# A change to a kernel

A Trainium2 kernel in raw Bass. Each change is traced through the code before it is run; then its result is given, and at the end why.

## The inputs

From the reference program:

~~~python
kernel_name = 'mk_prb_d1_jaxref_r8_b80a78'
~~~

The reference program's inputs, by name, type and shape:

~~~text
L0_attn_x: float32 [2, 2048, 128]
L0_attn_W_spin: float32 [128, 128]
L0_attn_b_spin: float32 [128]
L0_attn_W_global: float32 [128, 128]
L0_attn_W_J: float32 [128, 128]
L0_attn_beta: float32 [1]
L0_ffn_Wg: float32 [16, 128]
L0_ffn_bg: float32 [16]
L0_ffn_Wgu: float32 [16, 128, 256]
L0_ffn_bgu: float32 [16, 256]
L0_ffn_Wd: float32 [16, 128, 128]
L0_ffn_bd: float32 [16, 128]
~~~

## The kernel

This version passes the check below. Parts that the changes do not touch are left out, as marked.

~~~python
from contextlib import ExitStack
import concourse.bass as bass
from concourse import mybir
F32 = mybir.dt.float32
F32R = mybir.dt.float32r
BF16 = mybir.dt.bfloat16
U32 = mybir.dt.uint32
I32 = mybir.dt.int32
ALU = mybir.AluOpType
ACT = mybir.ActivationFunctionType
AX = mybir.AxisListType
P = 128
EPS = 1e-5
LIMIT = 7.0
ALPHA = 1.702
def build(nc, x, W_spin, b_spin, W_global, W_J, beta, Wg, bg, Wgu, bgu, Wd, bd, out):
    NB, N, D = x.shape
    NE, _, F2 = Wgu.shape
    F = F2 // 2
    assert D == P and F == P and N == 2048 and NB == 2 and NE == 16
    TB = N // P
    NT = NB * TB
    CB = TB // 4
    NCH = NT // 4
    NSB = NCH
    STEPS = NSB * TB
    NSLOT_TILES = 2 * NT + NE
    NG = NSLOT_TILES // 4
    WC = F2 + D
    AC = D + NE
    SCALE = 1.0 / float(D) ** 0.5
    BIG = 3.0e38
    LAG = 2
    RING = 4
    MOE_AT = 5 * TB - 4
    x_v = x.rearrange("b (p t) d -> b p t d", p=P)
    out_v = out.rearrange("b (p t) d -> b p t d", p=P)
    slots_x = nc.dram_tensor("slots_x", [NSLOT_TILES * P, D], F32, kind="Internal").ap()
    slots_y = nc.dram_tensor("slots_y", [NSLOT_TILES * P, D], F32, kind="Internal").ap()
    b_d = nc.dram_tensor("b_d", [NE, 2 * D], F32, kind="Internal").ap()
    b_slots = nc.dram_tensor("b_slots", [2, NSLOT_TILES * D], F32, kind="Internal").ap()
    eid_d = nc.dram_tensor("eid_d", [NSLOT_TILES, 1], I32, kind="Internal").ap()
    slots_x_v = slots_x.rearrange("(s p) d -> p s d", p=P)
    slots_y_v = slots_y.rearrange("(s p) d -> p s d", p=P)
    with ExitStack() as ctx:
        def sb(name, shape, dt=F32):
            return ctx.enter_context(nc.sbuf_tensor(name, shape, dt))
        def over(*groups):
            for group in groups[:-1]:
                with ExitStack() as turn:
                    yield [turn.enter_context(nc.sbuf_tensor(*t)) for t in group]
            yield [sb(*t) for t in groups[-1]]
        def sem(name):
            return ctx.enter_context(nc.semaphore(name))
# ... lines 55 to 64 left out
        sl = sb("sl", [P, NT, AC])
        field, logit = sl[:, :, 0:D], sl[:, :, D:AC]
        (w3_st,), (ph,) = over((("w3_st", [P, 4, P], F32),), (("ph", [P, RING, 512], F32R),))
        (wg_f,), (pl,) = over((("wg_f", [NE, P], F32),), (("pl", [P, RING, 512], F32R),))
        (_, w_f), (w2,) = over((("w_pad", [P, NE, WC], F32), ("w_f", [P, NE, WC], F32)), (("w2", [P, 2, NE, WC], F32R),))
        wh, wl = w2[:, 0], w2[:, 1]
        wb = sb("wb", [P, 2, 512], F32R)
        xs = sb("xs", [P, 2, 4, D])
        oT, oT_part = sb("oT", [P, 512]), sb("oT_part", [P, 512])
        b_rows = sb("b_rows", [NSLOT_TILES, 2, D], F32R)
# ... lines 75 to 85 left out
        AE = sb("AE", [P, NB, D + 2])
# ... lines 87 to 110 left out
        b_st = th[0:NE, 0:WC]
        ohb = xs[:, 1].rearrange("p a d -> p (a d)").bitcast(BF16)[:, 0:NT * NE]
        mean_bc = wglT
        wgu0 = late[:].rearrange("p (e n) -> p e n", e=NE)
        bufs = [late[:, 512 * k:512 * k + 512] for k in range(8)]
        KEY, OH1, OH2, TOT, INC, RANK = (w.rearrange("p (t e) -> p t e", t=NT) for w in bufs[0:6])
        MASK = bufs[6].rearrange("p (e t) -> p e t", e=NE)
# ... lines 118 to 120 left out
        def slot_hl(k):
            return tuple(w[:, k].rearrange("p (a b) -> p a b", a=4) for w in (ph, pl))
        slotT = [slot_hl(0), slot_hl(1)]
        gatedT = [slot_hl(2), slot_hl(3)]
        PS = ctx.enter_context(nc.psum_tensor("PS", [P, 8, 512], F32))
        S = PS[:, 0:3]
        E = PS[:, 3]
        MX = PS[:, 4:6]
        O = PS[:, 6:8]
        T = MX
        ld_x = [sem(f"ld_x{c}") for c in range(NCH)]
        ld_w, ld_g, ld_o = sem("ld_w"), sem("ld_g"), sem("ld_o")
        ld_b, ld_e, ld_e0 = sem("ld_b"), sem("ld_e"), sem("ld_e0")
# ... lines 134 to 147 left out
        mean_in, mean_ready, o_kept = sem("mean_in"), sem("mean_ready"), sem("o_kept")
        tanh_ready, part_kept = sem("tanh_ready"), sem("part_kept")
        wfold, w_row, w_hi, w_lo = sem("wfold"), sem("w_row"), sem("w_hi"), sem("w_lo")
        b_one, bd_hi, bd_lo, bd_kept = sem("b_one"), sem("bd_hi"), sem("bd_lo"), sem("bd_kept")
        b_found, b_kept, b_in = sem("b_found"), sem("b_kept"), [sem("b_in0"), sem("b_in1")]
        eid_kept, cols_in, wb_clear = sem("eid_kept"), sem("cols_in"), sem("wb_clear")
        dlt, exp_dlt, share = sem("dlt"), sem("exp_dlt"), sem("share")
        oh_ready, routed, eid_ready, route_done = sem("oh_ready"), sem("routed"), sem("eid_ready"), sem("route_done")
        scat = [[sem(f"scat0_{q}") for q in range(4)], [sem("scat1")]]
        weights_in, w_kept, ones_in = sem("weights_in"), sem("w_kept"), sem("ones_in")
        route_dve, route_pool = sem("route_dve"), sem("route_pool")
        xg_in = [sem("xg_in0"), sem("xg_in1")]
        y_out, y_sum = [sem(f"y_out{n}") for n in range(3)], sem("y_sum")
        t_fill, t_hi, t_lo = sem("t_fill"), sem("t_hi"), sem("t_lo")
        gu_done, y_done = sem("gu_done"), sem("y_done")
        gate_ready, up_ready, ga_ready = sem("gate_ready"), sem("up_ready"), sem("ga_ready")
        th_ready, au_ready, y_ready, y_last = sem("th_ready"), sem("au_ready"), sem("y_ready"), sem("y_last")
        gat = [sem(f"gat{k}") for k in range(NSB - 1)]
        gat_half = [sem("gat_half0"), sem("gat_half1")]
        x_added, both_added, fin_ready = sem("x_added"), sem("both_added"), sem("fin_ready")
        stored = [sem(f"stored{k}") for k in range(NSB)]
        TURN_AT = {1 + 2 * i: 4 + i for i in range(4)}
        SPIN_AT = {4 + h: [(1, h)] for h in range(8)}
        GLOBAL_AT = {12: 0, 14: 1}
        COUNT_AT = {16: 0, 17: 1}
        ROW_HI_AT = {32 + c: c for c in range(CB)}
        ROW_LO_AT = {44 + c: c for c in range(CB)}
        WEIGHT_HI_AT = {20 + 2 * n: n for n in range(NE)}
        WEIGHT_LO_AT = {**{28 + n: (n,) for n in range(4)}, **{40 + n: (n,) for n in range(4, 8)},
                        **{60 + n: (8 + 2 * n, 9 + 2 * n) for n in range(4)}}
        def field_at(i):
            k, r = divmod(i - 24, TB)
            return (k, r // 2) if k >= 0 and r in (0, 2) and k != 7 else None
        def query_at(i):
            if i in (4 * TB - 1, 4 * TB + 12):
                return 6 if i == 4 * TB - 1 else None
            return i // TB + 2 if i % TB == 12 and i // TB + 2 < NSB else None
        s_order = [("T", 0), ("T", 1), ("T", 2), ("G", 0), ("T", 3), ("G", 1)]
        e_order = [("S", 0, h) for h in range(8)]
# ... lines 187 to 202 left out
        e_no = {u: n for n, u in enumerate(e_order)}
        def e_at(use):
            return O[:, 1] if use[0] == "S" and use[2] % 2 else E
        def e_before(use):
            n = e_no[use]
            odd = [use[0] == "S" and use[2] % 2 for use in e_order[:n + 1]]
            return max([m + 1 for m in range(n) if odd[m] == odd[n]], default=0)
        def mx_no(k, q):
            return k * 17 + q
        def maxima_at(j):
            return range(-(-4 * j // 3), -(-4 * (j + 1) // 3)) if j < 12 else ()
        def rows_fill(g):
            return g if isinstance(g, int) and g < 3 else 2 * g - 3
        def gated_fill(g):
            return g + NG if isinstance(g, int) and g >= NG - 3 else 2 * g + 4
        def bc(ap, shape, at):
            return ap.unsqueeze(at).broadcast_to(shape)
        def tiles4(ap):
            return ap.rearrange("p (a b) -> p a b", a=4)
        block = ctx.enter_context(nc.Block())
        @block.sync
        def _(sp):
            with nc.allow_non_contiguous_dma(reason="small vectors"):
                def load_x(c):
                    b, t = c // CB, 4 * (c % CB)
                    sp.dma_start(xn[:, 4 * c:4 * c + 4], x_v[b][:, t:t + 4]).then_inc(ld_x[c], 16)
                load_x(0)
                sp.dma_start(w3_st[:, 0], W_spin).then_inc(ld_w, 16)
                sp.dma_start(spinT[:, 0:1], b_spin.unsqueeze(1)).then_inc(ld_w, 16)
                sp.dma_start(w3_st[:, 1], W_J).then_inc(ld_w, 16)
                load_x(1)
# ... lines 234 to 243 left out
                sp.dma_start(w_f[:, :, 0:F2], Wgu.rearrange("e k n -> k e n")).then_inc(ld_e, 16)
                sp.dma_start(wgu0, Wgu[:, 0].partition_broadcast(P)).then_inc(ld_e0, 16)
                sp.dma_start(w_f[:, :, F2:WC], Wd.rearrange("e k n -> k e n")).then_inc(ld_e, 16)
                sp.wait_ge(consts, 10)
                sp.dma_start(
                    slots_x.rearrange("(p r) d -> p (r d)", p=P).rearrange("p (a n) -> p a n", n=4 * D),
                    bc(xs[:, 0].rearrange("p a d -> p (a d)"), [P, NSLOT_TILES // 4, 4 * D], 1)).then_inc(zeroed, 16)
                sp.wait_ge(b_one, 1)
                sp.wait_ge(wfold, 4)
                sp.dma_start(w_f[0:1, :, 0:F2], b_st[:, 0:F2]).then_inc(w_row, 16)
                sp.wait_ge(bd_hi, 1)
                sp.wait_ge(bd_lo, 1)
                sp.dma_start(b_d.rearrange("e (s n) -> e s n", s=2), b_rows[0:NE].bitcast(F32)).then_inc(bd_kept, 16)
                def tokens_in(k):
                    if k >= 2:
                        sp.wait_ge(x_added, k - 1)
                    sp.dma_start(xs[:, k % 2], x_v[k // CB][:, 4 * (k % CB):4 * (k % CB) + 4]).then_inc(ld_x[k], 16)
                sp.wait_ge(zeroed, 16)
                tokens_in(0)
                sp.wait_ge(e_fill, e_no["R", 1] + 1)
                tokens_in(1)
                sp.wait_ge(eid_ready, 1)
                sp.dma_start(eid_d, eid[0:NSLOT_TILES]).then_inc(eid_kept, 16)
                sp.wait_ge(eid_kept, 16)
                sp.dma_start(cols_of[:], eid_d.rearrange("(o g a) z -> o g (a z)", o=1, a=4)).then_inc(cols_in, 16)
                tokens_in(2)
                tokens_in(3)
                sp.wait_ge(b_found, 16)
                sp.dma_start(b_slots.rearrange("s (t n) -> t s n", t=NSLOT_TILES), b_rows[:].bitcast(F32)).then_inc(b_kept, 16)
                def bias_in(g, u):
                    if g >= 2:
                        sp.wait_ge(y_done, 2 * g - 2)
                    sp.dma_start(wb[0:2, u].bitcast(F32), b_slots[:, 512 * g:512 * g + 512]).then_inc(b_in[u], 16)
                sp.wait_ge(b_kept, 16)
                sp.wait_ge(wb_clear, 1)
                bias_in(0, 0)
                bias_in(1, 1)
                tokens_in(4)
                for s in scat[0]:
                    sp.wait_ge(s, 16 * NT // 4)
                sp.wait_ge(scat[1][0], 16 * NT)
                sp.wait_ge(s_fill, s_no["X", CB * TB - 1] + 1)
                for u in range(2):
                    sp.dma_start(xy[:, u], slots_x_v[:, 4 * u:4 * u + 4]).then_inc(xg_in[u], 16)
                def rows_in(g, u):
                    sp.wait_ge(t_fill, rows_fill(g) + 1)
                    sp.dma_start(xy[:, u], slots_x_v[:, 4 * g + 8:4 * g + 12]).then_inc(xg_in[u], 16)
                def results_out(n):
                    if n == NG - 2:
                        sp.wait_ge(y_last, 2)
                    elif n == NG - 1:
                        sp.wait_ge(y_last, 3)
                        sp.wait_ge(y_sum, NG - 1)
                    else:
                        sp.wait_ge(y_sum, n + 1)
                    sp.dma_start(slots_y_v[:, 4 * n:4 * n + 4], yr[:, n % 3, :, 0:D]).then_inc(y_out[n % 3], 16)
                for g in range(4):
                    rows_in(g, g % 2)
                for g in range(2, NG):
                    if g + 4 < NG:
                        rows_in(g + 2, g % 2)
                    bias_in(g, g % 2)
                    if g >= 3:
                        results_out(g - 3)
                for n in range(NG - 3, NG):
                    results_out(n)
                tokens_in(5)
                tokens_in(6)
                for k in range(NSB):
                    if k == 4:
                        tokens_in(7)
                    for h in range(2 if k == NSB - 1 else 1):
                        t = 4 * (k % CB) + 2 * h
                        n = 2 if k == NSB - 1 else 4
                        sp.wait_ge(fin_ready, k + 1 + h)
                        sp.dma_start(out_v[k // CB][:, t:t + n], made[:, k % 4, 2 * h:2 * h + n]).then_inc(stored[k], 16)
                for k in range(NSB):
                    sp.wait_ge(stored[k], 32 if k == NSB - 1 else 16)
        @block.gpsimd
        def _(pool):
            g = nc.gpsimd
            g.memset(ident[:], 0.0).then_inc(consts, 1)
# ... lines 326 to 336 left out
            g.iota(iot[:], [[1, NSLOT_TILES]], base=0, channel_multiplier=0).then_inc(consts, 1)
            g.memset(xs[:, 0], 0.0).then_inc(consts, 1)
            g.memset(nmz[:], 0.0).then_inc(consts, 1)
            g.memset(AE[:, :, D:D + 2], 0.0).then_inc(consts, 1)
# ... lines 341 to 345 left out
            def rows_hi(c):
                g.tensor_copy(rows[c // CB][:, 0, 4 * (c % CB):4 * (c % CB) + 4], xn[:, 4 * c:4 * c + 4]).then_inc(row_h[c // CB], 1)
            def rows_lo(c):
                b, t = c // CB, 4 * (c % CB)
                g.tensor_tensor(rows[b][:, 1, t:t + 4], xn[:, 4 * c:4 * c + 4], rows[b][:, 0, t:t + 4].bitcast(F32),
                                ALU.subtract).then_inc(row_l[b], 1)
            def rows_of(c):
                rows_hi(c)
                pool.wait_ge(row_h[0], c + 1)
                rows_lo(c)
            def scales(c):
                n, q = c - CB, slice(4 * c, 4 * c + 4)
                pool.wait_ge(dev_in, c + 1)
                g.tensor_scalar(mv[:, q, 1], mv[:, q, 1], EPS, None, ALU.add).then_inc(var_up, 1)
                g.tensor_scalar(mv[:, q, 0], mv[:, q, 0], -1.0, None, ALU.mult).then_inc(var_up, 1)
                pool.wait_ge(var_up, 2 * n + 2)
                g.tensor_tensor(rstd[:, q], mv[:, q, 1], nhalf[:], ALU.pow).then_inc(root, 1)
                pool.wait_ge(root, n + 1)
                g.tensor_tensor(shift[:, q], mv[:, q, 0], rstd[:, q], ALU.mult).then_inc(scale_ready, 1)
# ... lines 365 to 372 left out
            def fold(k):
                q = slice(k * NE // 4, (k + 1) * NE // 4)
                g.tensor_tensor(w_f[:, q, 0:F2], w_f[:, q, 0:F2], wgu0[:, q], ALU.subtract).then_inc(wfold, 1)
# ... lines 376 to 380 left out
            for c in range(6, NCH):
                scales(c)
                if c >= 6:
                    pool.wait_ge(scale_ready, c - CB + 1)
                    for t in range(4 * c, 4 * c + 4):
                        ins = g.tensor_scalar(xn[:, t, 1:D], xn[:, t, 1:D], rstd[:, t:t + 1], shift[:, t:t + 1], ALU.mult, ALU.add)
                    ins.then_inc(xn_ready[c], 1)
            pool.wait_ge(xn_ready[NCH - 1], 1)
# ... lines 389 to 391 left out
            g.memset(MASK, 1.0).then_inc(route_consts, 1)
            g.tensor_scalar(rev, iot[:, 0:NE], -1.0, float(NE), ALU.mult, ALU.add).then_inc(route_consts, 1)
            g.tensor_scalar(j128, iot[:, 0:NT], float(P), None, ALU.mult).then_inc(route_consts, 1)
            pool.wait_ge(route_consts, 2)
# ... lines 396 to 398 left out
            for b in range(NB):
# ... lines 400 to 403 left out
                if b:
                    pool.wait_ge(exp_dlt, 1)
                    g.tensor_scalar(mk[:, 7], mk[:, 5], 1.0, None, ALU.add).then_inc(share, 1)
                pool.wait_ge(route_dve, 3 * b + 3)
                g.tensor_tensor(oh3[:, tb], OH1[:, tb], OH2[:, tb], ALU.add).then_inc(oh_ready, 1)
            pool.wait_ge(share, 2)
            g.tensor_tensor(w12[:, 1], w12[:, 0], mk[:, 5], ALU.mult).then_inc(share, 1)
            INC_E, TOT_E = (w.rearrange("p (e t) -> p e t", e=NE) for w in (bufs[4], bufs[3]))
# ... lines 412 to 414 left out
            pool.wait_ge(route_pool, 5)
            g.tensor_tensor(INC_E, INC_E, bc(small[:, 4], flat, 2), ALU.add).then_inc(route_pool, 1)
            pool.wait_ge(route_dve, 9)
            g.tensor_tensor(KEY, OH1, RANK, ALU.mult).then_inc(route_pool, 1)
# ... lines 419 to 421 left out
            for c in range(2):
# ... lines 423 to 432 left out
                for q in range(4):
                    if c:
                        pool.wait_ge(scat[0][q], 16 * NT // 4)
                    part = slice(q * NT // 4, (q + 1) * NT // 4)
                    g.tensor_copy(xn[:, part, 0], w12[:, c, part]).then_inc(weights_in, 1)
                    pool.wait_ge(weights_in, 4 * c + q + 1)
                    for t in range(part.start, part.stop):
                        pool.indirect_dma_start(slots_x, bass.IndirectOffsetOnAxis(ap=posu[:, c, t:t + 1], axis=0),
                                                xn[:, t], None).then_inc(scat[c][0 if c else q], 16)
            def weights_out(n):
                u = n % 2
                pool.wait_ge(xg_in[u], 16 * (n // 2 + 1))
                g.tensor_copy(w_slot[:, n], xy[:, u, :, 0]).then_inc(w_kept, 1)
                pool.wait_ge(w_kept, n + 1)
                g.memset(xy[:, u, :, 0], 1.0).then_inc(ones_in, 1)
            def results_sum(n):
                pool.wait_ge(y_ready, 2 * n + 2)
                g.tensor_tensor(yr[:, n % 3, :, 0:D], yr[:, n % 3, :, 0:D], yr[:, n % 3, :, D:2 * D], ALU.add).then_inc(y_sum, 1)
            weights_out(0)
            weights_out(1)
            for n in range(NG):
                u = n % 2
                if n + 2 < NG:
                    weights_out(n + 2)
                pool.wait_ge(up_ready, n + 1)
                pool.wait_ge(gate_ready, n + 1)
                g.tensor_tensor(gu_sb[:, u, 1], gu_sb[:, u, 1], gu_sb[:, u, 0], ALU.mult).then_inc(au_ready, 1)
                if n >= 3:
                    results_sum(n - 3)
            results_sum(NG - 3)
            pool.wait_ge(y_ready, 2 * NG - 3)
            h1 = yr[:, (NG - 1) % 3, 2:4]
            g.tensor_tensor(h1[:, :, 0:D], h1[:, :, 0:D], h1[:, :, D:2 * D], ALU.add).then_inc(y_sum, 1)
            for n in range(3):
                pool.wait_ge(y_out[n], 16 * len(range(n, NG, 3)))
            def gather(k, c, t, done):
                pool.indirect_dma_start((made[:, k % 4], gy[:, k % 2])[c][:, t], None, slots_y,
                                        bass.IndirectOffsetOnAxis(ap=posu[:, c, 4 * k + t:4 * k + t + 1], axis=0)
                                        ).then_inc(done, 16)
            for k in range(NSB - 1):
                for c in range(2):
                    if c and k >= 2:
                        pool.wait_ge(both_added, k - 1)
                    if c == 0 and k >= 4:
                        pool.wait_ge(stored[k - 4], 16)
                    for t in range(4):
                        gather(k, c, t, gat[k])
            pool.wait_ge(stored[NSB - 5], 16)
            pool.wait_ge(both_added, NSB - 2)
            for h in range(2):
                for c in range(2):
# ... lines 484 to 486 left out
        def _(pe):
            mm, turn = nc.tensor.matmul, nc.tensor.transpose
            def three(o, ah, al, bh, bl, start=True, stop=True):
                mm(o, ah, bh, start=start, stop=False)
                mm(o, ah, bl, start=False, stop=False)
                return mm(o, al, bh, start=False, stop=stop)
            def s_bank(*use):
                n = s_no[use]
                if n >= 3:
                    pe.wait_ge(s_lo, n - 2)
                return S[:, n % 3]
            def e_bank(*use):
                if e_before(use):
                    pe.wait_ge(e_free, e_before(use))
                return e_at(use)
            def mx_bank(k, q):
                n = mx_no(k, q)
                if n >= 2:
                    before, use = divmod(n - 2, 17)
                    if use == 16:
                        pe.wait_ge(cr_done, before + 1)
                    else:
                        pe.wait_ge(mx_free, 16 * before + use + 1)
                return MX[:, n % 2]
            pe.wait_ge(consts, 4)
            pe.wait_ge(folded, 2)
# ... lines 513 to 518 left out
            def turn_tokens(c):
                o = s_bank("T", c)
                pe.wait_ge(xn_ready[c], 1)
                for a in range(4):
                    m = turn(o[:, a * P:(a + 1) * P], xn[:, 4 * c + a], ident[:])
                m.then_inc(s_fill, 1)
            def queries(k):
                o = s_bank("G", k)
                b, c = k // CB, k % CB
                pe.wait_ge(s_lo, s_no["T", k] + 1)
                xh, xl = (xT[b][:, a, 512 * c:512 * c + 512] for a in range(2))
                three(o, Hh[:], Hl[:], xh, xl).then_inc(s_fill, 1)
            def maxima(k, q, a, c):
                o = mx_bank(k, q)
                if q == 0:
                    pe.wait_ge(s_hi, s_no["G", k] + 1)
                mm(o, gq[:, k % 3, 0, a * P:(a + 1) * P], xT[k // CB][:, 0, 512 * c:512 * c + 512],
                   start=True, stop=True).then_inc(mx_fill, 1)
            def shift_row(k):
                o = mx_bank(k, 16)
                pe.wait_ge(nmz_ready, k + 1)
                for a in range(4):
                    m = turn(o[:, a * P:(a + 1) * P], nmz[:, a], ident[:])
                m.then_inc(mx_fill, 1)
            def idle_products(n):
                for _ in range(n):
                    mm(O[:, 1, P:2 * P], ident[:], ident[:], start=True, stop=True)
# ... lines 546 to 557 left out
            def spins_and_logits(b, h):
                o = e_bank("S", b, h)
                pe.wait_ge(s_lo, s_no["T", CB * b + h // 2] + 1)
                for a in range(2):
                    t = 2 * h + a
                    tok = slice(t * P, (t + 1) * P)
                    m = three(o[:, a * AC:(a + 1) * AC], xT[b][:, 0, tok], xT[b][:, 1, tok], RGh[:], RGl[:])
                m.then_inc(e_fill, 1)
# ... lines 566 to 576 left out
            def turn_slots(u, bank, count):
                pe.wait_ge(ones_in, count)
                for a in range(4):
                    m = turn(T[:, bank, a * P:(a + 1) * P], xy[:, u, a], ident[:])
                m.then_inc(t_fill, 1)
            def score(i):
                k, j = divmod(i, TB)
                b = k // CB
                o = s_bank("X", i)
                if MOE_AT <= i < MOE_AT + 3:
                    pe.wait_ge(up_ready, NG if s_no["X", i] % 3 == 2 else NG - 1)
                if j == 0:
                    pe.wait_ge(cr_done, k + 1)
                    if b and k == CB:
                        pe.wait_ge(s_lo, s_no["T", NCH - 1] + 1)
                three(o, xT[b][:, 0, j * P:(j + 1) * P], xT[b][:, 1, j * P:(j + 1) * P],
                      gq[:, k % 3, 0], gq[:, k % 3, 1]).then_inc(s_fill, 1)
# ... lines 594 to 611 left out
            def global_row(b):
                o = e_bank("M", b)
                pe.wait_ge(mean_ready, b + 1)
                mm(o[:, 0:P], mean_bc[:], Cg[:], start=True, stop=True).then_inc(e_fill, 1)
            def count_pairs(k):
                o = e_bank("R", k)
                pe.wait_ge(oh_ready, 2)
                mm(o, (onesb, tri)[k][:], ohb, start=True, stop=True).then_inc(e_fill, 1)
# ... lines 620 to 632 left out
            def step(i):
                k, j = divmod(i, TB)
                if not MOE_AT <= i < MOE_AT + 4:
                    score(i)
                if i in TURN_AT:
                    turn_tokens(TURN_AT[i])
                if query_at(i):
                    queries(query_at(i))
                if k + 1 < NSB:
                    for q in maxima_at(j):
                        maxima(k + 1, q, q // 4, q % 4)
                    if j == 13:
                        shift_row(k + 1)
                if i >= LAG and not MOE_AT <= i < MOE_AT + LAG:
                    values(i - LAG)
                if i in (MOE_AT - 2, MOE_AT - 1):
                    pe.wait_ge(mx_free, 16 * (MOE_AT // TB + 1) + 15 + i % 2)
                    turn_slots(i % 2, 1 - i % 2, i % 2 + 1)
                for use in SPIN_AT.get(i, ()):
                    spins_and_logits(*use)
                if i in GLOBAL_AT:
                    global_row(GLOBAL_AT[i])
                if i in COUNT_AT:
                    count_pairs(COUNT_AT[i])
                if field_at(i):
                    fields(*field_at(i))
# ... lines 659 to 662 left out
            def experts_of(g):
                _, columns = nc.values_load_multi_w_load_instructions(
                    cols_of[:, g], engines=(mybir.EngineType.PE,), min_val=0, max_val=(NE - 1) * WC,
                    skip_runtime_bounds_check_because="the chip's own list of experts")
                return columns
            def gate_up(u, columns):
                xh, xl = slotT[u]
                for a, e in enumerate(columns):
                    cols = bass.ds(e, F2)
                    m = three(PS[:, 2 * u + a // 2, (a % 2) * F2:(a % 2 + 1) * F2], xh[:, a], xl[:, a], wh2[:, cols], wl2[:, cols])
                m.then_inc(gu_done, 1)
            def turn_gated(g, u, bank):
                pe.wait_ge(ga_ready, g + 1)
                for a in range(4):
                    m = turn(T[:, bank, a * P:(a + 1) * P], gu_sb[:, u, 1, a * P:(a + 1) * P], ident[:])
                m.then_inc(t_fill, 1)
# ... lines 679 to 695 left out
            def b_uses(g, u):
                return 8 * (g - u) + 16
# ... lines 698 to 742 left out
        def _(act):
            A = nc.scalar.activation
            def deviation(c):
                act.wait_ge(dev_in, c + 1)
                A(rstd[:, 4 * c:4 * c + 4], mv[:, 4 * c:4 * c + 4, 1], ACT.Sqrt, bias=epsc[:]).then_inc(dev_out, 1)
            def normalise(c, first=0, last=4):
                if c < CB:
                    act.wait_ge(rstd_ready, c + 1)
                else:
                    act.wait_ge(scale_ready, c - CB + 1)
                for t in range(4 * c + first, 4 * c + last):
                    ins = A(xn[:, t, 1:D], xn[:, t, 1:D], ACT.Identity, bias=shift[:, t:t + 1], scale=rstd[:, t:t + 1])
                if last == 4:
                    ins.then_inc(xn_ready[c], 1)
            def tokens_hi(c):
                n, b = s_no["T", c], c // CB
                act.wait_ge(s_fill, n + 1)
                A(xT[b][:, 0, 512 * (c % CB):512 * (c % CB) + 512], S[:, n % 3], ACT.Identity,
                  accum_out=xsum[:, b, c % CB:c % CB + 1]).then_inc(s_hi, 1)
            def queries_hi(k):
                n = s_no["G", k]
                act.wait_ge(s_fill, n + 1)
                A(gq[:, k % 3, 0], S[:, n % 3], ACT.Copy).then_inc(s_hi, 1)
            def spins_out(b, h):
                act.wait_ge(e_fill, e_no["S", b, h] + 1)
                t = b * TB + 2 * h
                A(sl[:, t:t + 2], e_at(("S", b, h))[:, 0:2 * AC].rearrange("p (a n) -> p a n", a=2), ACT.Copy).then_inc(e_free, 1)
# ... lines 770 to 807 left out
            def exponent(i):
                n = s_no["X", i]
                act.wait_ge(s_fill, n + 1)
                A(S[:, n % 3], S[:, n % 3], ACT.Exp).then_inc(exp_done, 1)
            def prob_hi(i):
                n = s_no["X", i]
                if i >= RING:
                    act.wait_ge(pv_done, i - RING + 1)
                if MOE_AT <= i < MOE_AT + 2:
                    act.wait_ge(gu_done, NG - 1 + i - MOE_AT)
                if MOE_AT + 2 <= i < MOE_AT + 4:
                    act.wait_ge(y_done, 2 * (NG - 3 + i - MOE_AT))
                act.wait_ge(exp_done, i + 1)
                A(ph[:, i % RING], S[:, n % 3], ACT.Copy).then_inc(s_hi, 1)
            def shift_in(k):
                n = mx_no(k, 16)
                act.wait_ge(mx_fill, n + 1)
                A(gq[0:1, k % 3, 0], MX[0:1, n % 2], ACT.Copy).then_inc(cr_done, 1)
            def values_hi(k):
                act.wait_ge(pv_done, TB * (k + 1))
                A(oT[:], O[:, k % 2], ACT.Copy).then_inc(o_kept, 1)
            def rows_hi(n, bank, g, u):
                if not (isinstance(g, int) and g < 2):
                    act.wait_ge(gu_done, g - 1)
                act.wait_ge(t_fill, n + 1)
                A(slotT[u][0], tiles4(T[:, bank]), ACT.Copy).then_inc(t_hi, 1)
            def mean_out(b):
                act.wait_ge(mean_in, b + 1)
                if b:
                    act.wait_ge(e_fill, e_no["M", b - 1] + 1)
                A(mean_bc[:], ident[:], ACT.Identity, bias=xsum[:, b, CB:CB + 1], scale=0.0).then_inc(mean_ready, 1)
            def squash(k):
                act.wait_ge(e_free, e_no["F", k, 1] + 1)
                if k == 0:
                    act.wait_ge(ld_o, 16)
                A(field[:, 4 * k:4 * k + 4], field[:, 4 * k:4 * k + 4], ACT.Tanh, scale=betac[:]).then_inc(tanh_ready, 1)
            def step(i):
                k, j = divmod(i, TB)
                if not MOE_AT <= i < MOE_AT + 3:
                    exponent(i)
                    prob_hi(i)
                if i in TURN_AT:
                    tokens_hi(TURN_AT[i])
                if query_at(i):
                    queries_hi(query_at(i))
                if j == 13 and k + 1 < NSB:
                    shift_in(k + 1)
                for use in SPIN_AT.get(i, ()):
                    spins_out(*use)
                if j == 2 and k:
                    values_hi(k - 1)
                if j == 12 and k:
                    squash(k - 1)
                if i in (MOE_AT - 2, MOE_AT - 1):
                    act.wait_ge(pv_done, i - 1)
                    rows_hi(i % 2, 1 - i % 2, i % 2, i % 2)
                if i in (9, 13):
                    mean_out(i // 4 - 2)
                if i == 16:
                    act.wait_ge(e_fill, e_no["R", 0] + 1)
                    act.wait_ge(route_dve, 6)
                    A(bufs[3].rearrange("p (e t) -> p e t", e=NE), E.rearrange("p (t e) -> p e t", t=NT),
                      ACT.Copy).then_inc(e_free, 1)
                if i == 14:
                    act.wait_ge(dlt, 1)
                    A(mk[:, 5], mk[:, 4], ACT.Exp).then_inc(exp_dlt, 1)
                if i in WEIGHT_HI_AT:
                    n = WEIGHT_HI_AT[i]
                    if n == 0:
                        act.wait_ge(w_row, 16)
                    A(wh[:, n], w_f[:, n], ACT.Copy).then_inc(w_hi, 1)
                if i in ROW_HI_AT:
                    c = ROW_HI_AT[i]
                    if c == 0:
                        act.wait_ge(route_done, 1)
                    A(rows[1][:, 0, 4 * c:4 * c + 4, 1:D], xn[:, TB + 4 * c:TB + 4 * c + 4, 1:D], ACT.Copy).then_inc(row_h[1], 1)
# ... lines 884 to 888 left out
            def gated_hi(n, bank, g, u):
                if not (isinstance(g, int) and g < 2):
                    act.wait_ge(y_done, 2 * g - 2)
                act.wait_ge(t_fill, n + 1)
                A(gatedT[u][0], tiles4(T[:, bank]), ACT.Copy).then_inc(t_hi, 1)
            def sigmoid_half(g, u):
                act.wait_ge(gate_ready, g + 1)
                if not (isinstance(g, int) and g == 0):
                    act.wait_ge(ga_ready, g)
                A(th[:], gu_sb[:, u, 0], ACT.Tanh, scale=ALPHA).then_inc(th_ready, 1)
            def y_copy(g):
                if g >= 3:
                    act.wait_ge(y_out[g % 3], 16 * (g // 3))
                for h in range(2):
                    act.wait_ge(y_done, 2 * g + h + 1)
                    for a in range(2):
                        ins = A(yr[:, g % 3, 2 * h + a], O[:, h, 2 * D * a:2 * D * a + 2 * D], ACT.Copy,
                                scale=w_slot[:, g, 2 * h + a:2 * h + a + 1])
                    ins.then_inc(y_ready, 1)
# ... lines 908 to 934 left out
            for h in range(2):
                act.wait_ge(e_free, e_no["F", 7, h] + 1)
                f = field[:, NT - 4 + 2 * h:NT - 2 + 2 * h]
                A(f, f, ACT.Tanh, scale=betac[:]).then_inc(tanh_ready, 1)
        @block.vector
        def _(dve):
            v = nc.vector
            count = [0]
            def link(ins):
                count[0] += 1
                ins.then_inc(dchain, 1)
                dve.wait_ge(dchain, count[0])
            def moments(c):
                dve.wait_ge(ld_x[c], 16)
                for t in range(4 * c, 4 * c + 4):
                    ins = v.bn_stats(stats[:, t], xn[:, t])
                link(ins)
                for t in range(4 * c, 4 * c + 4):
                    ins = v.bn_aggr(mv[:, t], stats[:, t])
                ins.then_inc(dev_in, 1)
                v.memset(xn[:, 4 * c:4 * c + 4, 0:1], 1.0)
            def inverse(c):
                dve.wait_ge(dev_out, c + 1)
                r = rstd[:, 4 * c:4 * c + 4]
                link(v.reciprocal(r, r))
                v.scalar_tensor_tensor(out=shift[:, 4 * c:4 * c + 4], in0=mv[:, 4 * c:4 * c + 4, 0], scalar=-1.0, in1=r,
                                       op0=ALU.mult, op1=ALU.mult).then_inc(rstd_ready, 1)
            def normalise(c):
                if c < CB:
                    dve.wait_ge(rstd_ready, c + 1)
                    for t in range(4 * c, 4 * c + 4):
                        ins = v.tensor_scalar(xn[:, t, 1:D], xn[:, t, 1:D], rstd[:, t:t + 1], shift[:, t:t + 1], ALU.mult, ALU.add)
                else:
                    dve.wait_ge(scale_ready, c - CB + 1)
                    for t in range(4 * c, 4 * c + 4):
                        ins = v.scalar_tensor_tensor(out=xn[:, t, 1:D], in0=xn[:, t, 1:D], scalar=rstd[:, t:t + 1],
                                                     in1=shift[:, t:t + 1].broadcast_to([P, D - 1]), op0=ALU.mult, op1=ALU.add)
                ins.then_inc(xn_ready[c], 1)
            def lo(use, dst, high):
                n = s_no[use]
                dve.wait_ge(s_hi, n + 1)
                v.tensor_tensor(dst, S[:, n % 3], high.bitcast(F32), ALU.subtract).then_inc(s_lo, 1)
            def tokens_lo(c):
                xh, xl = (xT[c // CB][:, a, 512 * (c % CB):512 * (c % CB) + 512] for a in range(2))
                lo(("T", c), xl, xh)
            def queries_lo(k):
                lo(("G", k), gq[:, k % 3, 1], gq[:, k % 3, 0])
            def prob_lo(i):
                lo(("X", i), pl[:, i % RING], ph[:, i % RING])
            def maximum(k, q, a, c):
                n = mx_no(k, q)
                dve.wait_ge(mx_fill, n + 1)
                v.tensor_reduce(mx4[:, a, c:c + 1], MX[:, n % 2], AX.X, ALU.max).then_inc(mx_free, 1)
            def shifts(k):
                dve.wait_ge(mx_free, 16 * k + 16)
                v.tensor_reduce(nmz[:, :, 0], mx4[:], AX.X, ALU.max, negate=True).then_inc(nmz_ready, 1)
            def mean_step(b):
                dve.wait_ge(s_hi, s_no["T", CB * b + CB - 1] + 1)
                v.tensor_reduce(xsum[:, b, CB:CB + 1], xsum[:, b, 0:CB], AX.X, ALU.add).then_inc(mean_in, 1)
            def global_in(b):
                dve.wait_ge(e_fill, e_no["M", b] + 1)
                dve.wait_ge(w_cut, 1)
                v.tensor_tensor(AE[0:1, b, 0:D], E[0:1, 0:P], brow[:], ALU.add).then_inc(e_free, 1)
            def combine(k, h):
                w = D + 2
                dve.wait_ge(e_fill, e_no["F", k, h] + 1)
                parts = (MX[:, 0] if (k, h) == (7, 1) else E)[:, 0:2 * w].rearrange("p (a n) -> p a n", a=2)
                link(v.reciprocal(rden[:, 2 * h:2 * h + 2], parts[:, :, D]))
                for a in range(2):
                    t = 4 * k + 2 * h + a
                    ins = v.scalar_tensor_tensor(out=field[:, t], in0=parts[:, a, 0:D], scalar=rden[:, 2 * h + a:2 * h + a + 1],
                                                 in1=field[:, t], op0=ALU.mult, op1=ALU.add)
                ins.then_inc(e_free, 1)
            moments(0)
# ... lines 1009 to 1045 left out
            up_bias = b_st[:, 0:F2].rearrange("p (f s) -> p f s", s=2)[:, :, 1]
            v.tensor_scalar(up_bias, up_bias, 1.0, None, ALU.add).then_inc(b_one, 1)
            by_expert = "p (e t) -> p e t"
            flat = [P, NE, NT]
            TOT_F, INC_F = bufs[3], bufs[4]
            TOT_E, INC_E, KEY_E = (w.rearrange(by_expert, e=NE) for w in (bufs[3], bufs[4], bufs[0]))
            full = [P, NT, NE]
            half = [P, TB, NE]
            def choose(b, piece):
# ... lines 1055 to 1061 left out
                elif piece == 1:
                    dve.wait_ge(route_pool, 2 * b + 1)
                    link(v.tensor_reduce(mk[:, 1, tb], key, AX.X, ALU.max))
                    link(v.tensor_tensor(oh1, key, bc(mk[:, 1, tb], half, 2), ALU.is_equal))
                    link(v.scalar_tensor_tensor(out=lg, in0=oh1, scalar=-BIG, in1=lg, op0=ALU.mult, op1=ALU.add))
                elif piece == 2:
                    link(v.tensor_reduce(mk[:, 2, tb], lg, AX.X, ALU.max))
# ... lines 1069 to 1075 left out
            def route(piece):
# ... lines 1077 to 1079 left out
                elif piece == 5:
                    dve.wait_ge(e_free, e_no["R", 0] + 1)
                    link(v.tensor_tensor_scan(INC_F, bufs[6], TOT_F, 0.0, ALU.mult, ALU.add))
                    v.tensor_copy(small[:, 0], INC_E[:, :, NT - 1]).then_inc(route_dve, 1)
                    dve.wait_ge(route_dve, 7)
                elif piece == 6:
                    link(v.tensor_scalar(tiles_i[:], small[:, 0], float(P - 1), None, ALU.add))
                    link(v.tensor_scalar(tiles_i[:], tiles_i[:], 7, None, ALU.arith_shift_right))
                    link(v.tensor_copy(small[:, 1], tiles_i[:]))
                elif piece == 7:
                    link(v.memset(small[:, 2], 1.0))
                    link(v.tensor_tensor_scan(ends[:], small[:, 2], small[:, 1], 0.0, ALU.mult, ALU.add))
                    link(v.tensor_tensor(small[:, 3], ends[:], small[:, 1], ALU.subtract))
                    v.tensor_scalar(small[:, 4], small[:, 3], float(P), None, ALU.mult).then_inc(route_dve, 1)
                elif piece == 8:
                    dve.wait_ge(e_fill, e_no["R", 1] + 1)
                    dve.wait_ge(route_pool, 6)
                    v.tensor_tensor(RANK, E.rearrange("p (t e) -> p t e", t=NT), INC_E.rearrange("p e t -> p t e"),
                                    ALU.add).then_inc(e_free, 1)
                    dve.wait_ge(e_free, e_no["R", 1] + 1)
                    v.tensor_copy(small[:, 0], small[:, 1]).then_inc(route_dve, 1)
                elif piece in (9, 10):
                    c = piece - 9
                    dve.wait_ge(route_pool, 7 + c)
                    link(v.tensor_reduce(mk[:, 6], (KEY, TOT)[c], AX.X, ALU.add))
                    v.tensor_copy(posu[:, c], mk[:, 6]).then_inc(routed, 1)
                    dve.wait_ge(routed, c + 1)
# ... lines 1107 to 1109 left out
                elif piece == 12:
                    link(v.tensor_reduce(count_of, small[0:NSLOT_TILES, 3, 0:NE - 1], AX.X, ALU.add))
                    v.tensor_copy(eid_u[0:NSLOT_TILES], count_of)
                    v.tensor_scalar(eid[0:NSLOT_TILES], count_of, float(WC), None, ALU.mult).then_inc(eid_ready, 1)
                    dve.wait_ge(eid_ready, 1)
                    v.tensor_copy(small[:, 0], small[:, 1]).then_inc(route_done, 1)
            CHOOSE_AT = {7: (0, 0), 9: (0, 1), 10: (0, 2), 11: (0, 3), 12: (1, 0), 13: (1, 1), 14: (1, 2), 15: (1, 3)}
            ROUTE_AT = {16: 4, 17: 5, 18: 6, 19: 7, 20: 8, 22: 9, 23: 10, 24: 11, 25: 12}
            def slot_lo(n, bank, pair):
                dve.wait_ge(t_hi, n + 1)
                v.tensor_tensor(pair[1], tiles4(T[:, bank]), pair[0].bitcast(F32), ALU.subtract).then_inc(t_lo, 1)
            def add_x(k):
                dve.wait_ge(ld_x[k], 32)
                dve.wait_ge(tanh_ready, k + 1)
                f = field[:, 4 * k:4 * k + 4]
                v.tensor_tensor(f, f, xs[:, k % 2], ALU.add).then_inc(x_added, 1)
            def add_both(k):
                dve.wait_ge(gat[k], 128)
                v.tensor_tensor(made[:, k % 4], made[:, k % 4], gy[:, k % 2], ALU.add).then_inc(both_added, 1)
            def finish(k):
                dve.wait_ge(both_added, k + 1)
                dve.wait_ge(x_added, k + 1)
                m = made[:, k % 4]
                v.tensor_tensor(m, m, field[:, 4 * k:4 * k + 4], ALU.add).then_inc(fin_ready, 1)
            ADD_X_AT = {40: 0, 54: 1, 66: 2, 78: 3, 94: 4, 110: 5, 126: 6}
            BOTH_AT = {MOE_AT + 11 + 6 * k: k for k in range(7)}
            FINISH_AT = {MOE_AT + 13 + 6 * k + 2 * (k == 6): k for k in range(7)}
            def step(i):
                k, j = divmod(i, TB)
                if i and not MOE_AT <= i < MOE_AT + 3:
                    prob_lo(i - 1)
                    if i == MOE_AT - 1:
                        slot_lo(0, 1, slotT[0])
                    if i - 1 in TURN_AT:
                        tokens_lo(TURN_AT[i - 1])
                    if query_at(i - 1):
                        queries_lo(query_at(i - 1))
                if k + 1 < NSB:
                    for q in maxima_at(j):
                        maximum(k + 1, q, q // 4, q % 4)
                    if j == 12:
                        shifts(k + 1)
                if field_at(i):
                    combine(*field_at(i))
                if i in (8, 10):
                    mean_step(i // 2 - 4)
                if i - 1 in GLOBAL_AT:
                    global_in(GLOBAL_AT[i - 1])
                if i in CHOOSE_AT:
                    choose(*CHOOSE_AT[i])
                if i in ROUTE_AT:
                    route(ROUTE_AT[i])
                if i in ROW_LO_AT:
                    c = ROW_LO_AT[i]
                    t = 4 * c
                    dve.wait_ge(row_h[1], c + 1)
                    v.tensor_tensor(rows[1][:, 1, t:t + 4, 1:D], xn[:, TB + t:TB + t + 4, 1:D],
                                    rows[1][:, 0, t:t + 4, 1:D].bitcast(F32), ALU.subtract).then_inc(row_l[1], 1)
                for n in WEIGHT_LO_AT.get(i, ()):
                    dve.wait_ge(w_hi, n + 1)
                    v.tensor_tensor(wl[:, n], w_f[:, n], wh[:, n].bitcast(F32), ALU.subtract).then_inc(w_lo, 1)
                if i in ADD_X_AT:
                    add_x(ADD_X_AT[i])
                if i in BOTH_AT:
                    add_both(BOTH_AT[i])
                if i in FINISH_AT:
                    finish(FINISH_AT[i])
# ... lines 1177 to 1183 left out
            def gate_up(g, u):
                dve.wait_ge(gu_done, g + 1)
                t3 = PS[:, 2 * u:2 * u + 2].rearrange("p b (a f s) -> p (b a) f s", a=2, s=2)
                gate, up = (gu_sb[:, u, s].rearrange("p (a f) -> p a f", a=4) for s in range(2))
                v.tensor_scalar(gate, t3[:, :, :, 0], LIMIT, 0.5, ALU.min, ALU.mult).then_inc(gate_ready, 1)
                v.tensor_scalar(up, t3[:, :, :, 1], 1.0 - LIMIT, 1.0 + LIMIT, ALU.max, ALU.min).then_inc(up_ready, 1)
            def gated(g, u):
                dve.wait_ge(th_ready, g + 1)
                dve.wait_ge(au_ready, g + 1)
                v.scalar_tensor_tensor(out=gu_sb[:, u, 1], in0=th[:], scalar=1.0, in1=gu_sb[:, u, 1],
                                       op0=ALU.add, op1=ALU.mult).then_inc(ga_ready, 1)
            def expert_step(g, u, rows=True):
                gate_up(g, u)
                if rows:
                    slot_lo(rows_fill(g + 2), 0, slotT[u])
                slot_lo(gated_fill(g - 1), 1, gatedT[1 - u])
                gated(g, u)
# ... lines 1201 to 1209 left out
            def y_copy(g, halves=2):
                dve.wait_ge(y_out[g % 3], 16 * (g // 3))
                for h in range(halves):
# ... lines 1213 to 1218 left out
                    for a in range(2):
                        y = yr[:, g % 3, t[a], 0:D]
                        ins = v.scalar_tensor_tensor(out=y, in0=parts[:, a, 1], scalar=w_slot[:, g, t[a]:t[a] + 1], in1=y,
                                                     op0=ALU.mult, op1=ALU.add)
                    ins.then_inc(y_last, 1)
            y_copy(NG - 2)
# ... lines 1225 to 1232 left out
            combine(7, 1)
            dve.wait_ge(ld_x[7], 32)
            m = made[:, 3]
            f = field[:, NT - 4:NT]
            for h in range(2):
                t = slice(2 * h, 2 * h + 2)
                dve.wait_ge(tanh_ready, NSB + h)
                link(v.tensor_tensor(f[:, t], f[:, t], xs[:, 1, t], ALU.add))
            for h in range(2):
                t = slice(2 * h, 2 * h + 2)
                dve.wait_ge(gat_half[h], 64)
                link(v.tensor_tensor(m[:, t], m[:, t], gy[:, 1, t], ALU.add))
                v.tensor_tensor(m[:, t], m[:, t], f[:, t], ALU.add).then_inc(fin_ready, 1)
_INS = ["L0_attn_x", "L0_attn_W_spin", "L0_attn_b_spin", "L0_attn_W_global", "L0_attn_W_J", "L0_attn_beta",
        "L0_ffn_Wg", "L0_ffn_bg", "L0_ffn_Wgu", "L0_ffn_bgu", "L0_ffn_Wd", "L0_ffn_bd"]
def kernel(**inputs):
# ... lines 1249 to 1254 left out
    for name in _INS:
        a = _np.ascontiguousarray(inputs[name])
        arrays[f"in_{name}"] = a
        args.append(nc.dram_tensor(f"in_{name}", a.shape, _mybir.dt.from_np(a.dtype), kind="ExternalInput").ap())
    shape = inputs["L0_attn_x"].shape
    args.append(nc.dram_tensor("out_y", shape, _mybir.dt.float32, kind="ExternalOutput").ap())
    build(nc, *args)
    r = _run(nc, [arrays], core_ids=[0])
    return r.results[0]["out_y"]
~~~

## The check

Each version is built for the chip and then run in the instruction-level simulator with its race detector on. The run must end, and the outputs must be finite and agree with the reference within bounds. A version can fail by a data race, a semaphore race, a deadlock, NaN or inf, wrong values, a read of memory that it has not written, or a refusal by the build. The simulator fills memory that was never written with NaN and refuses most reads of bytes that still belong to an earlier tile. The race detector takes semaphore waits and drains, with what follows from them, as order. Queue order serves between TensorE's matmuls and transposes, except in the row-tile case below; on another engine it does not order a compute instruction's write after an earlier compute instruction's read, whatever the distance. It also counts as data races, when nothing orders them, two engines on one PSUM bank and 32-partition quadrant, reads included; two matmuls from different row tiles of one tiling mode into one bank and quadrant; and two Pool instructions in which different Q7 cores both read or both write the same 16 partitions, the cores being counted from each operand's start partition. A wait on an engine's compute instruction covers its earlier compute instructions. Most reads of SBUF or PSUM bytes last written under another tensor's name are refused, padding included.

## Change 1, to the kernel above

~~~diff
--- before.py
+++ after.py
@@ -164,7 +164,7 @@
         th_ready, au_ready, y_ready, y_last = sem("th_ready"), sem("au_ready"), sem("y_ready"), sem("y_last")
         gat = [sem(f"gat{k}") for k in range(NSB - 1)]
         gat_half = [sem("gat_half0"), sem("gat_half1")]
-        x_added, both_added, fin_ready = sem("x_added"), sem("both_added"), sem("fin_ready")
+        x_first, x_added, both_added, fin_ready = sem("x_first"), sem("x_added"), sem("both_added"), sem("fin_ready")
         stored = [sem(f"stored{k}") for k in range(NSB)]
         TURN_AT = {1 + 2 * i: 4 + i for i in range(4)}
         SPIN_AT = {4 + h: [(1, h)] for h in range(8)}
@@ -215,6 +215,8 @@
             return g if isinstance(g, int) and g < 3 else 2 * g - 3
         def gated_fill(g):
             return g + NG if isinstance(g, int) and g >= NG - 3 else 2 * g + 4
+        def tokens_added(k):
+            return (x_first, k + 1) if k < 3 else (x_added, k - 2)
         def bc(ap, shape, at):
             return ap.unsqueeze(at).broadcast_to(shape)
         def tiles4(ap):
@@ -256,7 +258,7 @@
                 sp.dma_start(b_d.rearrange("e (s n) -> e s n", s=2), b_rows[0:NE].bitcast(F32)).then_inc(bd_kept, 16)
                 def tokens_in(k):
                     if k >= 2:
-                        sp.wait_ge(x_added, k - 1)
+                        sp.wait_ge(*tokens_added(k - 2))
                     sp.dma_start(xs[:, k % 2], x_v[k // CB][:, 4 * (k % CB):4 * (k % CB) + 4]).then_inc(ld_x[k], 16)
                 sp.wait_ge(zeroed, 16)
                 tokens_in(0)
@@ -266,8 +268,6 @@
                 sp.dma_start(eid_d, eid[0:NSLOT_TILES]).then_inc(eid_kept, 16)
                 sp.wait_ge(eid_kept, 16)
                 sp.dma_start(cols_of[:], eid_d.rearrange("(o g a) z -> o g (a z)", o=1, a=4)).then_inc(cols_in, 16)
-                tokens_in(2)
-                tokens_in(3)
                 sp.wait_ge(b_found, 16)
                 sp.dma_start(b_slots.rearrange("s (t n) -> t s n", t=NSLOT_TILES), b_rows[:].bitcast(F32)).then_inc(b_kept, 16)
                 def bias_in(g, u):
@@ -278,7 +278,6 @@
                 sp.wait_ge(wb_clear, 1)
                 bias_in(0, 0)
                 bias_in(1, 1)
-                tokens_in(4)
                 for s in scat[0]:
                     sp.wait_ge(s, 16 * NT // 4)
                 sp.wait_ge(scat[1][0], 16 * NT)
@@ -299,6 +298,8 @@
                     sp.dma_start(slots_y_v[:, 4 * n:4 * n + 4], yr[:, n % 3, :, 0:D]).then_inc(y_out[n % 3], 16)
                 for g in range(4):
                     rows_in(g, g % 2)
+                tokens_in(2)
+                tokens_in(3)
                 for g in range(2, NG):
                     if g + 4 < NG:
                         rows_in(g + 2, g % 2)
@@ -307,6 +308,7 @@
                         results_out(g - 3)
                 for n in range(NG - 3, NG):
                     results_out(n)
+                tokens_in(4)
                 tokens_in(5)
                 tokens_in(6)
                 for k in range(NSB):
@@ -448,6 +450,13 @@
             def results_sum(n):
                 pool.wait_ge(y_ready, 2 * n + 2)
                 g.tensor_tensor(yr[:, n % 3, :, 0:D], yr[:, n % 3, :, 0:D], yr[:, n % 3, :, D:2 * D], ALU.add).then_inc(y_sum, 1)
+            def add_x(k):
+                pool.wait_ge(ld_x[k], 32)
+                pool.wait_ge(tanh_ready, k + 1)
+                f = field[:, 4 * k:4 * k + 4]
+                g.tensor_tensor(f, f, xs[:, k % 2], ALU.add).then_inc(x_first, 1)
+            add_x(0)
+            add_x(1)
             weights_out(0)
             weights_out(1)
             for n in range(NG):
@@ -463,6 +472,7 @@
             pool.wait_ge(y_ready, 2 * NG - 3)
             h1 = yr[:, (NG - 1) % 3, 2:4]
             g.tensor_tensor(h1[:, :, 0:D], h1[:, :, 0:D], h1[:, :, D:2 * D], ALU.add).then_inc(y_sum, 1)
+            add_x(2)
             for n in range(3):
                 pool.wait_ge(y_out[n], 16 * len(range(n, NG, 3)))
             def gather(k, c, t, done):
@@ -1128,10 +1138,10 @@
                 v.tensor_tensor(made[:, k % 4], made[:, k % 4], gy[:, k % 2], ALU.add).then_inc(both_added, 1)
             def finish(k):
                 dve.wait_ge(both_added, k + 1)
-                dve.wait_ge(x_added, k + 1)
+                dve.wait_ge(*tokens_added(k))
                 m = made[:, k % 4]
                 v.tensor_tensor(m, m, field[:, 4 * k:4 * k + 4], ALU.add).then_inc(fin_ready, 1)
-            ADD_X_AT = {40: 0, 54: 1, 66: 2, 78: 3, 94: 4, 110: 5, 126: 6}
+            ADD_X_AT = {78: 3, 94: 4, 110: 5, 126: 6}
             BOTH_AT = {MOE_AT + 11 + 6 * k: k for k in range(7)}
             FINISH_AT = {MOE_AT + 13 + 6 * k + 2 * (k == 6): k for k in range(7)}
             def step(i):
~~~

### Trace

1. Hunks in order.
- Semaphore `x_first` is added.
- `tokens_added(k)` returns `(x_first, k+1)` for k<3, else `(x_added, k-2)`.
- `tokens_in(k)`, k>=2, waits on `tokens_added(k-2)`. It writes `xs[:, k%2]` and raises `ld_x[k]`.
- SP drops `tokens_in(2)` and `tokens_in(3)` after the `cols_of` load, and `tokens_in(4)` after `bias_in(1, 1)`.
- SP issues `tokens_in(2)` and `(3)` after the four `rows_in`, and `(4)` after the last `results_out`.
- Pool gains `add_x(0)` and `add_x(1)` before `weights_out(0)`, and `add_x(2)` after the `h1` sum. They touch `field` and `xs`.
- DVE `finish` waits on `tokens_added(k)`, and `ADD_X_AT` loses 40, 54 and 66.

2. Constants: TB=16, NT=32, CB=4, NSB=8, NG=20, MOE_AT=76. Steps 0 to 75 precede the expert phase and steps 76 to 127 follow it.

3. Do the counts match the new split? Pool raises `x_first` to 1, 2, 3 for k=0, 1, 2. DVE raises `x_added` to 1, 2, 3, 4 for k=3, 4, 5, 6. `tokens_added` gives (x_first,1), (x_first,2), (x_first,3), (x_added,1), (x_added,2), (x_added,3), (x_added,4). Each names exactly the addition of chunk k. Chunk 7 is added in the DVE tail without either semaphore in the printed lines. Each semaphore has one incrementing engine, so no two engines' increments can meet one wait.

4. Is `xs` overwritten too early?
- `tokens_in(2)` writes half 0 after x_first>=1, the completion of Pool's read in `add_x(0)`.
- `tokens_in(3)` writes half 1 after x_first>=2.
- `tokens_in(4)` writes half 0 after x_first>=3. Pool's `add_x(2)` had waited for `ld_x[2]` 32, so the earlier DMA write has landed too.
- `tokens_in(5)` writes half 1 after x_added>=1, the DVE addition of chunk 3.
- `tokens_in(6)` waits for 2 and `tokens_in(7)` for 3, which are the additions of chunks 4 and 5.

The other tenants are the zeros in half 0 and `ohb` in half 1. They are closed by `sp.wait_ge(zeroed, 16)` and `sp.wait_ge(e_fill, e_no["R", 1] + 1)`, both unmoved.

5. Can `ld_x[k] >= 32` be met by a partial mix? `load_x(k)` gives the first 16 and `tokens_in(k)` the other 16. The total is 32 only when both DMAs are complete, which agrees with the Trainium skill's DMA page: only the full count means the data has landed. The `moments` wait at 16 must not be reachable by the second DMA. Chunks 2, 3 and 4 are issued later than before and behind `x_first`, which follows `tanh_ready`. That lies far downstream of normalised tokens.

6. Does Pool read `field` in order? Chunk k is written by ACT in `spins_out`, by DVE in `combine`, then by ACT in `squash(k)`. `squash` waits `e_free` past ("F", k, 1) and raises `tanh_ready`. Its calls come at j==12 of block k+1: steps 28, 44, 60, 76, 92 for k=0 to 4. Pool waits `tanh_ready` k+1, so the Tanh write is complete. The next reader is DVE `finish(k)`, closed by the wait on `x_first` k+1. The logits live in `sl[:, :, D:AC]`, disjoint columns.

7. Is the new Pool instruction legal? Both inputs and the output are fp32 SBUF views [128, 4, 128], with a row step of 144 for `field`. No PSUM is touched. All operands start at partition 0, so each Q7 core stays on its own 16 partitions.
Neighbours: before `add_x(0)` are scatters reading `xn`. After `add_x(1)` come `weights_out` on `xy` and `w_slot`. `add_x(2)` follows the `h1` sum on `yr`. The printed lines name none of these as `field` or `xs`. In-place elementwise use covers the same bytes.

8. Deadlock at the first Pool calls? `add_x(0)` needs `tokens_in(0)` and step 28 of ACT. `add_x(1)` needs `tokens_in(1)` and step 44. Both DMAs are issued early by SP. Would steps up to 44 need later Pool work? What follows on Pool in the printed code is `weights_out`, the expert products, sums and gathers. PE first needs `ones_in` at step 74, in `turn_slots`. No cycle arises.

9. SP at the new `tokens_in(2)` and `(3)`: the preceding `rows_in(0..3)` need t_fill 1 to 4. Their producers need `ones_in`, and Pool reaches `weights_out(0)` only after both additions. When SP gets there, x_first is therefore already 2. These two calls block nothing.

10. SP at the new `tokens_in(4)`: the loop gives `results_out(0..16)`, then 17, 18 and 19. `results_out(19)` wants y_sum 19. Pool supplies 17 from n=3..19, one from `results_sum(NG - 3)`, and one from `h1`: 19. Then `add_x(2)` waits for `ld_x[2]`, already issued, and tanh_ready 3 from step 60, before the experts. It comes before the `y_out` waits, so SP and Pool do not hold each other. SP then passes x_first>=3.

11. Later DVE trips. Step 78 `add_x(3)` needs `ld_x[3]` 32, issued mid-expert phase, and tanh_ready 4, from ACT step 76, whose ("F", 3, 1) is combined at step 74. Step 94 needs `ld_x[4]`, issued after `results_out(19)`. That depends on `y_last` 3 from `y_copy` and on Pool sums, and not on step 94. Step 110 needs `ld_x[5]`, released by step 78. Step 126 needs `ld_x[6]`, released by step 94. No wait points forward.

12. Finishes and stores: `finish(k)` runs at 89, 95, 101, 107, 113, 119 and 127. Chunks 0 to 2 use x_first. Chunk 3 at 107 follows step 78, chunk 4 at 113 follows 94, chunk 5 at 119 follows 110, and chunk 6 at 127 follows 126. Before `tokens_in(7)`, SP stores k=0..3 on fin_ready 1 to 4, then waits x_added 3 from step 110. Only the tail reads chunk 7.

13. Do the removed SP waits matter indirectly? Formerly x_added 1 to 3 ordered SP after DVE step 66 before the `xy` loads.
- The `b_slots` copy keeps `b_found` 16, and `wb` keeps `wb_clear`.
- The `slots_x` reads keep all scatter waits.
- The `xy` loads keep s_fill past ("X", 63). Through `s_bank` that also implies `s_lo` for about step 60, and it covers PE's earlier reads.

The allocation of `xy` is left out, so its old tenant cannot be named. The retained score wait at 63 fits the last score on `xT[0]`, whose DVE writes precede PE's reads. Nothing printed needs DVE step 66 there.

14. Do removed DVE waits matter? DVE loses `ld_x` 0 to 2 and `tanh_ready` 1 to 3 as observations. Its next uses of `xs` wait on their own `ld_x`, and `combine` writes other chunks. `finish` regains the order through x_first. In the printed lines no DVE write relied on those three waits.

15. Parts of `route`, `values` and `y_copy` and some allocations are left out, leaving a small risk of a hidden alias or an unseen `x_added` wait. One extra semaphore is a small growth. The riskiest new access is Pool's in-place `field` addition between ACT's Tanh and DVE's `finish`. It is closed by `pool.wait_ge(tanh_ready, k + 1)` and `dve.wait_ge(*tokens_added(k))`. The forecast is that the version passes.

Verdict before the run: it passes the check (chance of passing: 88 in 100).

### Result

The version passed the check.

## Why change 1 passed

A near version failed with a semaphore race:

~~~text
SemaphoreRace: SP (I-220) waits for semaphore $221 x_added >= 3, which can be met by Pool (I-780) (incremented it to 3) and also by DVE (I-6850) (incremented it to 4): on hardware the wait may pass after either.
~~~

From that version to this one:

~~~diff
--- before.py
+++ after.py
@@ -165,5 +165,5 @@
         gat = [sem(f"gat{k}") for k in range(NSB - 1)]
         gat_half = [sem("gat_half0"), sem("gat_half1")]
-        x_added, both_added, fin_ready = sem("x_added"), sem("both_added"), sem("fin_ready")
+        x_first, x_added, both_added, fin_ready = sem("x_first"), sem("x_added"), sem("both_added"), sem("fin_ready")
         stored = [sem(f"stored{k}") for k in range(NSB)]
         TURN_AT = {1 + 2 * i: 4 + i for i in range(4)}
@@ -216,4 +216,6 @@
         def gated_fill(g):
             return g + NG if isinstance(g, int) and g >= NG - 3 else 2 * g + 4
+        def tokens_added(k):
+            return (x_first, k + 1) if k < 3 else (x_added, k - 2)
         def bc(ap, shape, at):
             return ap.unsqueeze(at).broadcast_to(shape)
@@ -257,5 +259,5 @@
                 def tokens_in(k):
                     if k >= 2:
-                        sp.wait_ge(x_added, k - 1)
+                        sp.wait_ge(*tokens_added(k - 2))
                     sp.dma_start(xs[:, k % 2], x_v[k // CB][:, 4 * (k % CB):4 * (k % CB) + 4]).then_inc(ld_x[k], 16)
                 sp.wait_ge(zeroed, 16)
@@ -453,5 +455,5 @@
                 pool.wait_ge(tanh_ready, k + 1)
                 f = field[:, 4 * k:4 * k + 4]
-                g.tensor_tensor(f, f, xs[:, k % 2], ALU.add).then_inc(x_added, 1)
+                g.tensor_tensor(f, f, xs[:, k % 2], ALU.add).then_inc(x_first, 1)
             add_x(0)
             add_x(1)
@@ -1137,5 +1139,5 @@
             def finish(k):
                 dve.wait_ge(both_added, k + 1)
-                dve.wait_ge(x_added, k + 1)
+                dve.wait_ge(*tokens_added(k))
                 m = made[:, k % 4]
                 v.tensor_tensor(m, m, field[:, 4 * k:4 * k + 4], ALU.add).then_inc(fin_ready, 1)
~~~

The place most easily broken is the count behind `x_added`, because the additions of chunks 0 to 2 move to Pool while 3 to 6 stay on DVE. What keeps it right is `return (x_first, k + 1) if k < 3 else (x_added, k - 2)`, together with Pool's `.then_inc(x_first, 1)`: each semaphore is raised by one engine, so each value names one addition.

The near version let both engines raise `x_added`. Its message names SP's wait for `x_added >= 3`, met by Pool's increment to 3 and also by DVE's to 4. From `sp.wait_ge(x_added, k - 1)`, value 3 is the wait in `tokens_in(4)`, which follows the addition of chunk 2. Pool's instruction is then likely `add_x(2)` and DVE's likely `add_x(3)`. DVE's `add_x(3)` waits for `ld_x[3]` and `tanh_ready`, neither of which follows from Pool's `add_x(2)`. If DVE adds chunk 3 first, the count can reach 3 while Pool still reads `xs[:, 0]`, which `tokens_in(4)` overwrites.

The deciding rule is the check's semaphore-race rule, as the message shows it at work: an increment that could meet a wait in place of one that the wait counts must be ordered after that wait or after the increments that it counts. The harm on the chip follows from the code and is not run.

The trace in hindsight. The forecast was right. Step 3 decided it: "Each semaphore has one incrementing engine". Step 4 closes the reuse of `xs`, steps 8 to 11 the deadlock question.

Step 14 is loosely worded in "DVE loses `ld_x` 0 to 2": `moments` still has `dve.wait_ge(ld_x[c], 16)`, and what DVE loses is the waits at 32. Step 7 says "The printed lines name none of these as `field` or `xs`", which holds for the neighbours it lists.

Step 13 rested on the left-out allocation of `xy`, and step 15 on unseen `route`, `values` and `y_copy` lines. The pass settles for the checker the doubts about a hidden alias and an unseen `x_added` wait.

To carry over. When part of a series of compute operations moves to another engine, check, for every wait on their shared counter, that each increment it does not count is ordered after the wait or after the increments that it counts; a counter for each engine is one way to get this.
